# A change to a kernel

A Trainium2 kernel in raw Bass. Each change is traced through the code before it is run; then its result is given, and at the end why.

## The inputs

The reference program's inputs, by name, type and shape:

~~~text
x: float32 [1024, 512]
src: int32 [17408]
dst: int32 [17408]
edge_attr_20: float32 [17408, 20]
edge_attr_3: float32 [17408, 3]
edge_type_4: int32 [17408]
edge_weight: float32 [17408]
L0_gnn_weight: float32 [512, 512]
L0_ffn_Wq: float32 [512, 1024]
L0_ffn_bq: float32 [1024]
L0_ffn_keys: float32 [8, 2, 256, 64]
L0_ffn_w_down: float32 [65536, 512]
L0_ffn_w_up: float32 [65536, 512]
L1_gnn_W_self: float32 [512, 512]
L1_gnn_b_self: float32 [512]
L1_gnn_W_rel: float32 [4, 512, 512]
L1_gnn_b_rel: float32 [4, 512]
L1_gnn_ln1_g: float32 [512]
L1_gnn_ln1_b: float32 [512]
L1_gnn_ln2_g: float32 [512]
L1_gnn_ln2_b: float32 [512]
L1_gnn_W_ffn1: float32 [512, 1024]
L1_gnn_b_ffn1: float32 [1024]
L1_gnn_W_ffn2: float32 [1024, 512]
L1_gnn_b_ffn2: float32 [512]
L1_ffn_gate_w: float32 [8, 512]
L1_ffn_w1: float32 [8, 512, 32]
L1_ffn_b1: float32 [8, 32]
L1_ffn_w2: float32 [8, 32, 512]
L1_ffn_b2: float32 [8, 512]
L2_gnn_W_in2f_s: float32 [128, 128]
L2_gnn_W_in2f_v: float32 [128, 128]
L2_gnn_Wf1: float32 [20, 128]
L2_gnn_bf1: float32 [128]
L2_gnn_Wf2: float32 [128, 768]
L2_gnn_bf2: float32 [768]
L2_gnn_W1_s: float32 [256, 128]
L2_gnn_W1_v: float32 [256, 128]
L2_gnn_W2_s: float32 [128, 128]
L2_gnn_W2_v: float32 [128, 128]
L2_ffn_Wr: float32 [512, 8]
L2_ffn_W1: float32 [8, 512, 32]
L2_ffn_b1: float32 [8, 32]
L2_ffn_W2: float32 [8, 32, 512]
L2_ffn_b2: float32 [8, 512]
L3_gnn_W: float32 [1024, 512]
L3_gnn_b: float32 [512]
L3_ffn_Wg: float32 [512, 16]
L3_ffn_bg: float32 [16]
L3_ffn_We: float32 [16, 512, 512]
L3_ffn_be: float32 [16, 512]
~~~

## The kernel

This version passes the check below. Parts that the changes do not touch are left out, as marked.

~~~python
from contextlib import ExitStack
import math
# ... lines 3 to 8 stand in the diff
ACT = mybir.ActivationFunctionType
AX_X = mybir.AxisListType.X
P = 128
N = 1024
D = 512
NT = N // P
DC = D // P
E = 17408
EP = E // P
CH = EP + NT
SLOTS = CH * P
RS = 32
RD = 4
S_RBF, S_U, S_W, S_LO, S_OTHER = 0, 20, 23, 24, 25
D_W, D_LO, D_OTHER, D_TYPED = 0, 1, 2, 3
RBF = 20
EPS = 1e-5
ROWS = 16
PART = 4
FREED = 2
DEEP = 16
RING = 8
GROUP = EP // NT
KNOWN = 8
LEAD = 4
class Stage:
    def __init__(self, nc, tag):
        self.nc, self.tag, self.ctx, self.sems = nc, tag, ExitStack(), []
    def __enter__(self):
        return self
    def __exit__(self, *e):
        self.ctx.close()
        if self.sems:
            self.nc.clear_and_free_semaphores(self.sems)
            self.nc.all_engine_barrier(sem_only=True)
        return False
    def sb(self, name, shape, dt=F32):
        return self.ctx.enter_context(self.nc.sbuf_tensor(f"{self.tag}_{name}", shape, dt))
    def ps(self, name, shape=(P, D)):
        return self.ctx.enter_context(self.nc.psum_tensor(f"{self.tag}_{name}", list(shape), F32))
    def sem(self, name):
        self.sems.append(self.nc.alloc_semaphore(f"{self.tag}_{name}"))
        return self.sems[-1]
class Landings:
    def __init__(self, ctx, nc):
        self.sems = [ctx.enter_context(nc.semaphore(f"landed{k}")) for k in range(ROWS)]
        self.counts = [0] * ROWS
        self.scattered = [ctx.enter_context(nc.semaphore(f"scattered{u}")) for u in range(2)]
# ... lines 57 to 61 left out
class Shared:
    def __init__(self, nc, ctx):
        def sb(name, shape, dt=F32):
            return ctx.enter_context(nc.sbuf_tensor(name, shape, dt))
# ... lines 66 to 71 left out
        self.ones = sb("ones", [P, P])
        self.before = sb("before", [P, P])
# ... lines 74 to 86 left out
def make_constants(nc, c):
    with Stage(nc, "setup") as s:
        filled, made, bounded = s.sem("filled"), s.sem("made"), s.sem("bounded")
        with nc.Block() as block:
            @block.vector
            def _(dve):
                dve.memset(c.eps[:], EPS)
                dve.memset(c.ones[:], 1.0).then_inc(filled, 1)
# ... lines 95 to 97 left out
            def _(pool):
# ... lines 99 to 103 left out
                pool.affine_select(out=c.before[:], in_=c.ones[:], compare_op=ALU.is_gt, fill=0.0,
# ... lines 105 to 110 left out
def bin_edges(nc, c, a, loose_s):
    with Stage(nc, "bin") as s:
# ... lines 113 to 135 left out
        earlier, all_of = s.ps("earlier", [P, 2 * NT]), s.ps("all_of", [P, 2 * NT])
        keys_in, fields_in, padded = s.sem("keys_in"), s.sem("fields_in"), s.sem("padded")
        chain, counted, summed = s.sem("chain"), s.sem("counted"), s.sem("summed")
        cleared, x_in, squared, rooted = s.sem("cleared"), s.sem("x_in"), s.sem("squared"), s.sem("rooted")
        with nc.Block() as block:
# ... lines 141 to 161 left out
            def _(dve):
# ... lines 163 to 174 left out
                dve.sem_inc(cleared, 1)
# ... lines 176 to 182 left out
                link(dve.tensor_tensor(square[:], r, r, ALU.mult))
# ... lines 184 to 186 left out
                dve.scalar_tensor_tensor(out=rec_d[:, :, D_TYPED].bitcast(I32), in0=typ[:], scalar=float(N),
                                         in1=keys[:, 0, :], op0=ALU.mult, op1=ALU.add)
# ... lines 189 to 202 left out
                dve.tensor_tensor(r, r, length[:].unsqueeze(2).to_broadcast([P, EP, 3]), ALU.mult)
# ... lines 204 to 212 left out
                link(dve.tensor_tensor(shift[:], ends[:], chunks[:], ALU.subtract))
                link(dve.tensor_scalar(shift[:], shift[:], float(P), -1.0, ALU.mult, ALU.add))
                link(dve.tensor_tensor(shift[:].rearrange("p k b -> p (k b)"),
                                       shift[:].rearrange("p k b -> p (k b)"), earlier[:], ALU.add))
                for k in range(2):
                    for b in range(NT):
                        last = dve.scalar_tensor_tensor(out=rank[:, k, b, :], in0=rank[:, k, b, :],
                                                        scalar=shift[:, k, b:b + 1], in1=member[:, k, b, :],
                                                        op0=ALU.add, op1=ALU.mult)
# ... lines 222 to 229 left out
                dve.scalar_tensor_tensor(out=c.slot[:], in0=slot_i[:], scalar=float(CH), in1=chunk_i[:],
                                         op0=ALU.mult, op1=ALU.add)
# ... lines 232 to 244 left out
            def _(pe):
                pe.wait_ge(counted, 1)
                pe.matmul(earlier[:], c.before[:], total[:], start=True, stop=True)
                pe.matmul(all_of[:], c.ones[:], total[:], start=True, stop=True).then_inc(summed, 1)
class Scatter:
    def __init__(self, nc, c, s, order, loose, table, words):
# ... lines 251 to 254 left out
        self.copied, self.sent = s.sem("copied"), s.sem("sent")
    def copy(self, pool, g, u, first=False):
        if not first:
            pool.wait_ge(self.c.landings.scattered[u], self.base + (g - u) * (GROUP * 8))
        pool.tensor_copy(self.at[u][:], self.c.slot[:, self.order, bass.ds(g * GROUP, GROUP)])\
            .then_inc(self.copied, 1)
        pool.tensor_copy(self.recs[u][:], self.loose[:, bass.ds(g * GROUP, GROUP), :]).then_inc(self.copied, 1)
    def send(self, pool, g, u, columns):
        pool.wait_ge(self.copied, g * 2 + 2)
        pool.sem_inc(self.sent, 1)
# ... lines 265 to 267 left out
    def finish(self, pool, done):
        for u in range(2):
            pool.wait_ge(self.c.landings.scattered[u], self.base + EP // 2 * 16)
        pool.sem_inc(done, 1)
def norm(nc, c, tag, src, dst, affine=None, turned=None, columns=None, rows=None, residual=False, scatter=None):
    columns = columns or [slice(k * P, (k + 1) * P) for k in range(DC)]
    with Stage(nc, tag) as s:
# ... lines 275 to 280 left out
        stat, moment, rooted, inverted, centred, scaled, shifted, added = (s.sem(n) for n in (
            "stat", "moment", "rooted", "inverted", "centred", "scaled", "shifted", "added"))
        turned_ok, taken, stored, gains_in = s.sem("turned"), s.sem("taken"), s.sem("stored"), s.sem("gains_in")
        final = shifted if affine else centred
        with nc.Block() as block:
            if scatter:
                @block.gpsimd
                def _(pool):
                    scatter.copy(pool, 0, 0, first=True)
                    scatter.send(pool, 0, 0, range(GROUP))
            @block.sync
            def _(sp):
                if affine:
                    for k in range(2):
                        sp.dma_start(gains[:, k, :], affine[k].partition_broadcast(P)).then_inc(gains_in, 16)
# ... lines 296 to 301 left out
            def _(dve):
# ... lines 303 to 310 left out
                for t in range(NT):
                    dve.tensor_scalar(dst[:, t, :], src[:, t, :], mv[:, t, 0:1], rdev[:, t:t + 1],
                                      ALU.subtract, ALU.mult).then_inc(centred, 1)
                if affine:
                    dve.wait_ge(gains_in, 32)
                    for t in range(NT):
                        dve.wait_ge(centred, t + 1)
                        dve.tensor_tensor(dst[:, t, :], dst[:, t, :], gains[:, 0, :], ALU.mult).then_inc(scaled, 1)
# ... lines 319 to 326 left out
            def _(act):
                act.wait_ge(moment, NT)
                act.activation(dev[:], mv[:, :, 1], ACT.Sqrt, bias=c.eps[:]).then_inc(rooted, 1)
                if turned is not None:
                    for t in range(NT):
                        act.wait_ge(turned_ok, t + 1)
                        act.copy(turned[:, :, t * P:(t + 1) * P],
# ... lines 334 to 344 left out
def node_tables(nc, c, tag, weights, biases, table, scatter=None):
    R = weights.shape[0]
    with Stage(nc, tag) as s:
# ... lines 348 to 351 left out
        w_in, product, biased = s.sem("w_in"), s.sem("product"), s.sem("biased")
        stored = [s.sem(f"stored{k}") for k in range(4)]
        scattered, reloaded = s.sem("scattered_ok"), s.sem("reloaded")
        work = [(r, t) for r in range(R) for t in range(NT)]
        with nc.Block() as block:
            if scatter:
                @block.gpsimd
                def _(pool):
                    scatter.copy(pool, 1, 1, first=True)
                    scatter.send(pool, 1, 1, range(GROUP))
                    with pool.Fori(1, NT // 2) as i:
                        for u in range(2):
                            scatter.copy(pool, i * 2 + u, u)
# ... lines 365 to 367 left out
            def _(sp):
                for r in range(R):
                    sp.dma_start(w[:, r], weights[r].rearrange("(k p) d -> p k d", p=P)).then_inc(w_in, 16)
                    if biases is not None:
                        sp.dma_start(bias[:, r, :], biases[r].partition_broadcast(P)).then_inc(w_in, 16)
                for i, (r, t) in enumerate(work):
                    sp.wait_ge(biased, i + 1)
# ... lines 375 to 383 left out
            def _(pe):
                pe.wait_ge(w_in, 16 * R * (2 if biases is not None else 1))
                for i, (r, t) in enumerate(work):
                    if i >= 4:
                        pe.wait_ge(biased, i - 3)
# ... lines 389 to 393 left out
            def _(dve):
                for i, (r, t) in enumerate(work):
# ... lines 396 to 398 left out
                    if biases is not None:
                        dve.tensor_tensor(row[i % 4][:], out[i % 4][:], bias[:, r, :], ALU.add).then_inc(biased, 1)
                    else:
                        dve.tensor_copy(row[i % 4][:], out[i % 4][:]).then_inc(biased, 1)
# ... lines 403 to 407 left out
def aggregate(nc, c, tag, order, rec, index, lo, weight, table, total, degree=None, clear=False):
    with Stage(nc, tag) as s:
# ... lines 410 to 416 left out
        placed, marked, summed, added = s.sem("placed"), s.sem("marked"), s.sem("summed"), s.sem("added")
        issued, chain = s.sem("issued"), s.sem("chain")
        flat = total[:, :, :].rearrange("p t d -> p (t d)")
        LOOPS = CH // DEEP
        with nc.Block() as block:
            @block.gpsimd
            def _(pool):
                with pool.Fori(0, LOOPS) as i:
                    for h in range(DEEP // LEAD):
                        first = i * DEEP + h * LEAD
                        pool.wait_ge(summed, first + LEAD)
                        pool.tensor_copy(at[h][:], rec[:, bass.ds(first, LEAD), index].bitcast(I32))\
                            .then_inc(placed, 1)
                        pool.wait_ge(placed, i * (DEEP // LEAD) + h + 1)
                        pool.sem_inc(issued, 1)
# ... lines 432 to 437 left out
            def _(dve):
                dve.sem_inc(summed, DEEP)
                if clear:
                    dve.memset(flat, 0.0).then_inc(added, LEAD)
                else:
                    dve.sem_inc(added, LEAD)
                def one_hot(chunk, j):
                    dve.wait_ge(summed, chunk + 1)
                    low = rec[:, bass.ds(chunk, 1), lo:lo + 1].rearrange("p a b -> p (a b)")
                    if weight is None:
                        dve.tensor_scalar(hot[j][:], c.iota[:, 0:P], low, None, ALU.is_equal).then_inc(marked, 1)
                    else:
                        w = rec[:, bass.ds(chunk, 1), weight:weight + 1].rearrange("p a b -> p (a b)")
                        dve.tensor_scalar(hot[j][:], c.iota[:, 0:P], low, w,
                                          ALU.is_equal, ALU.mult).then_inc(marked, 1)
# ... lines 453 to 473 left out
                if degree is not None:
                    dve.wait_ge(summed, DEEP + CH)
                    for t in range(NT):
                        dve.scalar_tensor_tensor(out=scratch[:], in0=c.tile_of[:, order, :], scalar=float(t),
                                                 in1=deg[:], op0=ALU.is_equal, op1=ALU.mult).then_inc(chain, 1)
# ... lines 479 to 482 left out
            def _(pe):
                with pe.Fori(0, LOOPS) as i:
                    for j in range(DEEP):
                        chunk = i * DEEP + j
                        pe.wait_ge(marked, chunk + 1)
                        pe.wait_ge(added, chunk + 1)
                        if degree is not None:
                            pe.matmul(deg[:, bass.ds(chunk, 1)], hot[j][:], c.ones[:, 0:1], start=True, stop=True)
# ... lines 491 to 493 left out
def relation_update(nc, c, a, agg, degree, mixed):
    with Stage(nc, "l1u") as s:
# ... lines 496 to 499 left out
        w_in, product, read, scaled, summed, chain = (s.sem(n) for n in (
            "w_in", "product", "read", "scaled", "summed", "chain"))
        with nc.Block() as block:
            @block.sync
            def _(sp):
                sp.dma_start(w[:], a["L1_gnn_W_self"].rearrange("(k p) d -> p k d", p=P)).then_inc(w_in, 16)
                sp.dma_start(bias[:], a["L1_gnn_b_self"].partition_broadcast(P)).then_inc(w_in, 16)
# ... lines 507 to 517 left out
            def _(dve):
# ... lines 519 to 523 left out
                for t in range(NT):
# ... lines 525 to 527 left out
                    dve.scalar_tensor_tensor(out=mixed[:, t, :], in0=agg[:, t, :], scalar=rdeg[:, t:t + 1],
                                             in1=mixed[:, t, :], op0=ALU.mult, op1=ALU.add).then_inc(scaled, 1)
                    dve.wait_ge(scaled, t + 1)
                    dve.tensor_tensor(mixed[:, t, :], mixed[:, t, :], c.XL[:, t, :], ALU.add).then_inc(summed, 1)
def relation_mlp(nc, c, a, x1, x1t, out_sum):
    HC = 2 * D // P
    with Stage(nc, "l1m") as s:
# ... lines 535 to 541 left out
        w1_in, w2_in, upped, active, downed, read, summed = (s.sem(n) for n in (
            "w1_in", "w2_in", "upped", "active", "downed", "read", "summed"))
        work = [(h, n) for h in range(HC) for n in range(2)]
        with nc.Block() as block:
            @block.sync
            def _(sp):
# ... lines 548 to 550 left out
                sp.dma_start(b2[:], a["L1_gnn_b_ffn2"].partition_broadcast(P)).then_inc(w2_in, 16)
# ... lines 552 to 585 left out
def expert_mix(nc, c, tag, gate_t, w1_d, b1_d, w2_d, b2_d):
    with Stage(nc, tag) as s:
# ... lines 588 to 594 left out
        w_in, upped, active, gated, downed, added = (s.sem(n) for n in (
            "w_in", "upped", "active", "gated", "downed", "added"))
        work = [(h, n) for h in range(2) for n in range(2)]
        with nc.Block() as block:
# ... lines 599 to 630 left out
            def _(dve):
                for i, (h, n) in enumerate(work):
                    dve.wait_ge(active, i + 1)
                    part = hid[:, h, n * D:(n + 1) * D]
                    dve.tensor_tensor(part, part, wide[i][:], ALU.mult).then_inc(gated, 1)
# ... lines 636 to 638 left out
def capacity_gates(nc, c, a, gate_t):
    NE, CAP = 8, math.ceil(1.25 * N / 8)
    with Stage(nc, "cg") as s:
# ... lines 642 to 653 left out
        logits, earlier, all_of = (s.ps(n, [P, NT * NE]) for n in ("logits", "earlier", "all_of"))
        turn = [s.ps(f"turn{k}", [NE, D]) for k in range(2)]
        w_in, scored, cut, raised, chosen, counted, gates, turned, chain = (s.sem(n) for n in (
            "w_in", "scored", "cut", "raised", "chosen", "counted", "gates", "turned", "chain"))
        kept = s.sem("kept")
        def flat(t):
            return t[:].rearrange("p t e -> p (t e)")
        def over(t):
            return t.unsqueeze(2).to_broadcast([P, NT, NE])
        with nc.Block() as block:
# ... lines 664 to 667 left out
            def _(pe):
# ... lines 669 to 676 left out
                pe.matmul(all_of[:], c.ones[:], flat(taken), start=True, stop=True).then_inc(counted, 1)
# ... lines 678 to 686 left out
            def _(dve):
# ... lines 688 to 695 left out
                dve.tensor_tensor(probs[:], scores, over(top[:]), ALU.subtract).then_inc(cut, 1)
# ... lines 697 to 699 left out
                link(dve.tensor_tensor(probs[:], probs[:], over(sums[:]), ALU.mult))
# ... lines 701 to 707 left out
                for k in range(2):
                    last = dve.tensor_tensor(pick[:, k], c.iota[:, 0:NE].unsqueeze(1).to_broadcast([P, NT, NE]),
# ... lines 710 to 715 left out
                link(dve.tensor_tensor(gate[:], taken[:], probs[:], ALU.mult))
                link(dve.tensor_tensor(gate[:], gate[:], over(sums[:]), ALU.mult))
# ... lines 718 to 723 left out
                dve.scalar_tensor_tensor(out=flat(gate), in0=flat(place), scalar=float(CAP), in1=flat(gate),
                                         op0=ALU.is_lt, op1=ALU.mult).then_inc(gates, 1)
# ... lines 726 to 728 left out
def choice_gates(nc, c, a, gate_t):
    NE, CAP = 8, 64
    with Stage(nc, "eg") as s:
# ... lines 732 to 738 left out
        w_in, scored, cut, raised, chain = (s.sem(n) for n in ("w_in", "scored", "cut", "raised", "chain"))
        with nc.Block() as block:
# ... lines 741 to 756 left out
            def _(dve):
# ... lines 758 to 764 left out
                dve.tensor_scalar(top[:], top[:], -1.0, None, ALU.mult).then_inc(cut, 1)
# ... lines 766 to 768 left out
                link(dve.tensor_scalar(probs[:], probs[:], sums[:], None, ALU.mult))
# ... lines 770 to 773 left out
                link(dve.scalar_tensor_tensor(out=gate_t[:], in0=left[:], scalar=0.0, in1=probs[:],
                                              op0=ALU.is_lt, op1=ALU.mult))
def sage_update(nc, c, a, agg, degree):
    with Stage(nc, "l3u") as s:
# ... lines 778 to 783 left out
        w_in, mean, turned, taken, product, biased, clipped, chain = (s.sem(n) for n in (
            "w_in", "mean", "turned", "taken", "product", "biased", "clipped", "chain"))
        with nc.Block() as block:
            @block.sync
            def _(sp):
                sp.dma_start(w[:], a["L3_gnn_W"].rearrange("(k p) d -> p k d", p=P)).then_inc(w_in, 16)
                sp.dma_start(bias[:], a["L3_gnn_b"].partition_broadcast(P)).then_inc(w_in, 16)
            @block.tensor
            def _(pe):
# ... lines 793 to 800 left out
                for t in range(NT):
                    pe.wait_ge(taken, t + 1)
                    if t >= 4:
                        pe.wait_ge(biased, t - 3)
# ... lines 805 to 810 left out
            def _(act):
                for t in range(NT):
                    act.wait_ge(turned, t + 1)
                    act.copy(agg_t[:, :, t * P:(t + 1) * P],
                             turn[t % 2][:, :].rearrange("p (k n) -> p k n", k=DC)).then_inc(taken, 1)
            @block.vector
            def _(dve):
# ... lines 818 to 821 left out
                for t in range(NT):
                    dve.tensor_scalar(agg[:, t, :], agg[:, t, :], rdeg[:, t:t + 1], None, ALU.mult).then_inc(mean, 1)
                dve.wait_ge(w_in, 32)
                for t in range(NT):
                    dve.wait_ge(product, t + 1)
                    dve.wait_ge(turned, t + 1)
                    dve.tensor_tensor(agg[:, t, :], out[t % 4][:], bias[:], ALU.add).then_inc(biased, 1)
                    dve.wait_ge(biased, t + 1)
                    dve.scalar_tensor_tensor(out=c.X[:, t, :], in0=agg[:, t, :], scalar=0.0, in1=c.X[:, t, :],
                                             op0=ALU.max, op1=ALU.add).then_inc(clipped, 1)
def one_expert(nc, c, a):
    NE = 16
    with Stage(nc, "l3e") as s:
# ... lines 835 to 854 left out
        (w_in, base), = c.landings.take([DC + 1])
        g_in, spread, scored, cut, raised, picked, lined, product, biased, added, chain = (s.sem(n) for n in (
            "g_in", "spread", "scored", "cut", "raised", "picked", "lined", "product", "biased", "added",
            "chain"))
        with nc.Block() as block:
            @block.sync
            def _(sp):
                sp.dma_start(wg[:], a["L3_ffn_Wg"].rearrange("(k p) d -> p k d", p=P)).then_inc(g_in, 16)
                sp.dma_start(bg[:], a["L3_ffn_bg"].partition_broadcast(P)).then_inc(g_in, 16)
# ... lines 864 to 874 left out
            def _(pe):
# ... lines 876 to 881 left out
                for t in range(NT):
                    if t >= 4:
                        pe.wait_ge(biased, t - 3)
# ... lines 885 to 893 left out
            def _(dve):
# ... lines 895 to 900 left out
                link(dve.tensor_scalar(mean[:], mean[:], 1.0 / N, None, ALU.mult))
                dve.tensor_copy(mean_w[:], mean[:].unsqueeze(2).to_broadcast([P, DC, P])).then_inc(spread, 1)
# ... lines 903 to 905 left out
                dve.tensor_scalar(low[:], top[:, 0:1], -1.0, None, ALU.mult).then_inc(cut, 1)
# ... lines 907 to 910 left out
                link(dve.tensor_scalar(which[:], which[:], float(D), None, ALU.mult))
# ... lines 912 to 917 left out
                for t in range(NT):
                    dve.wait_ge(product, t + 1)
                    dve.tensor_tensor(c.XL[:, t, :], out[t % 4][:], bias[:], ALU.add).then_inc(biased, 1)
                    dve.wait_ge(biased, t + 1)
                    dve.scalar_tensor_tensor(out=c.X[:, t, :], in0=c.XL[:, t, :], scalar=gate[:], in1=c.X[:, t, :],
                                             op0=ALU.mult, op1=ALU.add).then_inc(added, 1)
HEADS, NKEYS, TOPK = 8, 256, 8
BANKS = 4
def memory_queries(nc, c, a, q):
    with Stage(nc, "m0q") as s:
# ... lines 928 to 930 left out
        w_in, product, biased = s.sem("w_in"), s.sem("product"), s.sem("biased")
        work = [(h, n) for h in range(HEADS) for n in range(2)]
        with nc.Block() as block:
# ... lines 934 to 938 left out
            def _(pe):
                pe.wait_ge(w_in, 32)
                for i, (h, n) in enumerate(work):
                    if i >= 4:
                        pe.wait_ge(biased, i - 3)
# ... lines 944 to 948 left out
            def _(act):
                act.wait_ge(w_in, 32)
                for i, (h, n) in enumerate(work):
                    act.wait_ge(product, i + 1)
                    act.activation(q[:, h, n * D:(n + 1) * D], out[i % 4][:], ACT.Identity,
                                   bias=bias[:, h:h + 1]).then_inc(biased, 1)
def memory_lookup(nc, c, a, q):
    with Stage(nc, "m0") as s:
# ... lines 957 to 977 left out
        keys_in, queried, scored, maxed, ranked = (s.sem(n) for n in ("keys_in", "queried", "scored", "maxed", "ranked"))
        steps, indexed, issued, shifted, raised = (s.sem(n) for n in ("steps", "indexed", "issued", "shifted", "raised"))
        dotted, valued, spread, used, added = (s.sem(n) for n in ("dotted", "valued", "spread", "used", "added"))
        waited, scattered, reloaded = s.sem("waited"), s.sem("scattered_ok"), s.sem("reloaded")
# ... lines 982 to 988 left out
        def over_tiles(engine, tile, before=None):
# ... lines 990 to 994 left out
        with nc.Block() as block:
# ... lines 996 to 1002 left out
            def _(act):
                def place_queries(T, p):
                    act.wait_ge(scored, T * PAIRS + p + 1)
                    for h in (2 * p, 2 * p + 1):
                        act.copy(query[h % BANKS][:], q[:, h, bass.ds(T * P, P)]).then_inc(queried, 1)
# ... lines 1008 to 1018 left out
                def tile(T, u, more):
                    for h in range(HEADS):
                        if more and h < PAIRS:
                            place_queries(T + 1, h)
                        spread_values(T, h)
                        if more and h == PAIRS + 1:
# ... lines 1025 to 1030 left out
            def _(pe):
# ... lines 1032 to 1048 left out
                def tile(T, u, more):
                    for h in range(HEADS):
                        if more and h < PAIRS:
# ... lines 1052 to 1058 left out
            def _(pool):
                def tile(T, u, more):
                    pool.wait_ge(indexed, T + 1)
                    pool.sem_inc(issued, 1)
                    scatter.copy(pool, T, u)
                    for h in range(HEADS):
                        scatter.send(pool, T, u, range(GROUP)[3 * h:3 * h + 3])
                        for first in range(0, TOPK, FREED):
                            pool.wait_ge(used, (T * HEADS + h) * TOPK + first + FREED)
                            pool.sem_inc(issued, 1)
# ... lines 1069 to 1077 left out
            def _(dve):
                dve.sem_inc(scored, 2)
                dve.sem_inc(ranked, 2)
                dve.sem_inc(spread, ROWS)
                dve.sem_inc(used, ROWS)
                dve.sem_inc(added, 2)
                def rank(T, p):
                    heads = [(h, k) for h in (2 * p, 2 * p + 1) for k in range(2)]
                    dve.wait_ge(scored, 2 + T * PAIRS + p + 1)
                    dve.sem_inc(waited, 1)
# ... lines 1088 to 1091 left out
                    dve.sem_inc(waited, 1)
# ... lines 1093 to 1095 left out
                def choose(T, u):
# ... lines 1097 to 1104 left out
                    link(dve.tensor_tensor(pairs[:], vals[:, :, 0, :].unsqueeze(3).to_broadcast(full),
                                           vals[:, :, 1, :].unsqueeze(2).to_broadcast(full), ALU.add))
                    dve.sem_inc(waited, 1)
# ... lines 1108 to 1110 left out
                    dve.sem_inc(waited, 1)
# ... lines 1112 to 1118 left out
                    dve.tensor_tensor(score[:], score[:], norms[:].unsqueeze(2).to_broadcast([P, HEADS, TOPK]),
                                      ALU.subtract).then_inc(shifted, 1)
                    link(dve.tensor_copy(half_no[:], half_at[:]))
                    wide = [P, 2 * HEADS * TOPK, TOPK]
                    link(dve.tensor_tensor(same[:].rearrange("p a n m -> p (a n) m"),
                                           c.iota[:, 0:TOPK].unsqueeze(1).to_broadcast(wide),
                                           half_no[:].rearrange("p a n -> p (a n)").unsqueeze(2).to_broadcast(wide),
                                           ALU.is_equal))
                    for k in range(2):
                        part = same[:, k].rearrange("p (h n) m -> p h n m", h=HEADS)
                        last = dve.tensor_tensor(part, part, key_no[:, :, k, :].unsqueeze(2).to_broadcast(full), ALU.mult)
                    link(last)
                    link(dve.tensor_reduce(chosen[:], same[:], AX_X, ALU.add))
                    dve.scalar_tensor_tensor(out=memory[u][:], in0=chosen[:, 0, :], scalar=float(NKEYS),
                                             in1=chosen[:, 1, :], op0=ALU.mult, op1=ALU.add).then_inc(indexed, 1)
                    for _ in range(STEPS - 4 - done[0]):
                        dve.sem_inc(steps, 1)
                        done[0] += 1
                def softmax(T, u):
# ... lines 1138 to 1143 left out
                    link(STEPS - 1, dve.tensor_tensor(share[u][:], score[:],
                                                      norms[:].unsqueeze(2).to_broadcast([P, HEADS, TOPK]), ALU.mult))
                    dve.sem_inc(steps, 1)
                def weigh(T, u, h):
                    for part in range(PARTS):
# ... lines 1149 to 1151 left out
                        for k in range(PART):
                            dve.wait_ge(landed[first + k][0], landed[first + k][1] + (T * (HEADS // 2) + h // 2 + 1) * 16)
                            last = dve.scalar_tensor_tensor(out=rows[first + k][:, 0:D], in0=c.XL[:, bass.ds(T, 1), :]
                                                            .rearrange("p a d -> p (a d)"), scalar=1.0,
                                                            in1=rows[first + k][:, 0:D], op0=ALU.mult, op1=ALU.mult,
# ... lines 1157 to 1160 left out
                        dve.scalar_tensor_tensor(out=value[place][:], in0=inner[place][:], scalar=0.0,
                                                 in1=share[u][:, h, part * PART:(part + 1) * PART],
                                                 op0=ALU.max, op1=ALU.mult).then_inc(valued, 1)
# ... lines 1164 to 1167 left out
                def tile(T, u, more):
                    for h in range(HEADS):
                        if more and 1 <= h <= PAIRS:
                            rank(T + 1, h - 1)
                        if more and h == PAIRS + 1:
                            choose(T + 1, 1 - u)
                        weigh(T, u, h)
                        if more and h == PAIRS + 1:
# ... lines 1176 to 1180 left out
                softmax(0, 0)
                over_tiles(dve, tile)
LOG2 = math.log(2.0)
Y0 = 1.0 / math.sqrt(4.0 * math.pi)
Y1 = math.sqrt(3.0 / (4.0 * math.pi))
QUAD = 4
BODY = 16
MADE = 4
AHEAD = 3
def vector_node_rows(nc, c, a):
    with Stage(nc, "t0") as s:
        w = s.sb("w", [P, 2, P])
        row = [s.sb(f"row{k}", [P, D]) for k in range(4)]
        out = [s.ps(f"out{k}") for k in range(4)]
        w_in, product, scaled = s.sem("w_in"), s.sem("product"), s.sem("scaled")
        stored = [s.sem(f"stored{k}") for k in range(4)]
        with nc.Block() as block:
            @block.sync
            def _(sp):
                sp.dma_start(w[:, 0, :], a["L2_gnn_W_in2f_s"]).then_inc(w_in, 16)
                sp.dma_start(w[:, 1, :], a["L2_gnn_W_in2f_v"]).then_inc(w_in, 16)
                for t in range(NT):
                    sp.wait_ge(scaled, t + 1)
                    sp.dma_start(c.rows[t * P:(t + 1) * P, :], row[t % 4][:]).then_inc(stored[t % 4], 16)
                for k in range(4):
                    sp.wait_ge(stored[k], 16 * (NT // 4))
            @block.tensor
            def _(pe):
                pe.wait_ge(w_in, 32)
                for t in range(NT):
                    if t >= 4:
                        pe.wait_ge(scaled, t - 3)
                    for k in range(DC):
                        last = pe.matmul(out[t % 4][:, k * P:(k + 1) * P], c.XLT[:, k, t * P:(t + 1) * P],
                                         w[:, min(k, 1), :], start=True, stop=True)
                    last.then_inc(product, 1)
            @block.scalar
            def _(act):
                for t in range(NT):
                    act.wait_ge(product, t + 1)
                    if t >= 4:
                        act.wait_ge(stored[t % 4], 16 * (t // 4))
                    act.mul(row[t % 4][:], out[t % 4][:], 1.0 / math.sqrt(P)).then_inc(scaled, 1)
def vector_messages(nc, c, a, total):
    Q, SA, SB, VA, VB = (k * P for k in (0, 1, 2, 3, 6))
    QUADS = BODY // QUAD
    with Stage(nc, "t2") as s:
# ... lines 1228 to 1234 stand in the diff
        above = [s.sb(f"above{b}", [P, D]) for b in range(QUADS)]
        hid = [s.sb(f"hid{b}", [P, D]) for b in range(QUADS)]
# ... lines 1237 to 1243 stand in the diff
        fps = [s.ps(f"fps{j}") for j in range(2)]
# ... lines 1245 to 1255 stand in the diff
        def over_bodies(engine, body):
            with engine.Fori(0, CH // BODY - 1) as i:
                body(i, True)
            body(CH // BODY - 1, False)
        with nc.Block() as block:
            @block.sync
            def _(sp):
# ... lines 1263 to 1269 stand in the diff
                    pool.wait_ge(summed, g * QUAD + 1)
                    pool.tensor_copy(at[h][:], c.rec_s[:, bass.ds(g * QUAD, QUAD), S_OTHER].bitcast(I32))\
                        .then_inc(placed, 1)
                def gather(g, h, k):
                    pool.wait_ge(placed, g + 1)
                    pool.wait_ge(summed, g * QUAD + k + 1)
                    pool.sem_inc(issued, 1)
                    pool.indirect_dma_start(rows[h * QUAD + k][:], None, c.rows[0:N, :],
                                            bass.IndirectOffsetOnAxis(ap=at[h][:, k:k + 1], axis=0))\
# ... lines 1279 to 1289 stand in the diff
                        b = j // QUAD + 1
                        if more or b < QUADS:
                            if j % QUAD == 0:
                                indices(i * QUADS + b, b % 2)
                            gather(i * QUADS + b, b % 2, j % QUAD)
                        vectors(i, j)
                indices(0, 0)
                for k in range(QUAD):
                    gather(0, 0, k)
                over_bodies(pool, body)
            @block.scalar
            def _(act):
                def attributes(g, b):
                    act.wait_ge(turned, g + 1)
                    act.sem_inc(waited, 1)
                    act.copy(attr[b % 2][:], c.rec_s[:, bass.ds(g * QUAD, QUAD), S_RBF:S_RBF + RBF]).then_inc(attr_ok, 1)
                def attributes_turned(g):
                    act.wait_ge(turned, 2 + g + 1)
                    act.copy(attr_t[:], turn[0:RBF, :]).then_inc(attr_t_ok, 1)
                def hidden(g, b):
                    act.wait_ge(pre_ok, g + 1)
                    act.wait_ge(hid_ok, g + 1)
                    act.activation(size[b][:], pre[:], ACT.Abs, bias=bf1[:]).then_inc(sized, 1)
                    act.activation(above[b][:], pre[:], ACT.Relu, bias=bf1[:]).then_inc(aboved, 1)
                    act.wait_ge(sized, g + 1)
                    act.activation(size[b][:], size[b][:], ACT.Exp, scale=-1.0).then_inc(raised, 1)
                def logarithm(g, b):
                    act.wait_ge(raised, g + 1)
                    act.activation(size[b][:], size[b][:], ACT.Ln, bias=c.ones[:, 0:1]).then_inc(logged, 1)
                def first_product(i, j):
                    slot = j % RING
                    act.wait_ge(outer, i * BODY + j + 1)
                    act.wait_ge(landed[slot][0], rows_in(i, j))
# ... lines 1323 to 1328 stand in the diff
                    act.sem_inc(waited, 1)
                    for i in range(3):
                        last = act.mul(mess[k][:, VA + i * P:VA + (i + 1) * P], mess[k][:, Q:Q + P],
                                       c.rec_s[:, bass.ds(q, 1), S_U + i:S_U + i + 1].rearrange("p a b -> p (a b)"))
                    last.then_inc(scaled, 1)
                def body(i, more):
                    for j in range(BODY):
                        if j < BODY - 1:
                            first_product(i, j + 1)
# ... lines 1338 to 1343 stand in the diff
                            if j % AHEAD == 0:
                                attributes(g, b)
                            elif j % AHEAD == 1:
                                attributes_turned(g)
                            else:
                                hidden(g, b)
                        elif more:
                            b = j - AHEAD * QUADS
                            logarithm((i + 1) * QUADS + b, b)
                for b in range(QUADS):
                    attributes(b, b)
                    attributes_turned(b)
                    hidden(b, b)
# ... lines 1357 to 1362 stand in the diff
                def turn_attributes(g, b, first=False):
                    pe.wait_ge(attr_ok, g + 1)
                    if not first:
                        pe.wait_ge(attr_t_ok, g)
                    for j in range(QUAD):
                        last = pe.transpose(turn[0:RBF, j * P:(j + 1) * P], attr[b % 2][:, j, :], c.ident[:])
                    last.then_inc(turned, 1)
                def hidden(g):
                    pe.wait_ge(attr_t_ok, g + 1)
                    pe.wait_ge(aboved, g + 1)
                    pe.matmul(pre[:], wf1[:], attr_t[:], start=True, stop=True).then_inc(pre_ok, 1)
                def sum_up(q, j):
                    k = j % MADE
                    pe.wait_ge(marked, q + 1)
                    pe.wait_ge(added, q + 1)
                    pe.wait_ge(outer, MADE + q + 1)
                    pe.wait_ge(vectored, q + 1)
                    pe.wait_ge(scaled, q + 1)
                    pe.matmul(part[j % 2][:, 0:D], hot[k][:], mess[k][:, P:P + D], start=True, stop=True)
                    pe.matmul(part[j % 2][:, D:2 * D], hot[k][:], mess[k][:, P + D:P + 2 * D], start=True, stop=True)\
                        .then_inc(summed, 1)
# ... lines 1384 to 1392 stand in the diff
                        if more and b < QUADS and j % AHEAD == 1:
                            turn_attributes(g, b)
                        if more and b < QUADS and j % AHEAD == 2:
                            hidden(g)
                        if j < BODY - 1:
                            filter_at(i, j + 1)
                        elif more:
# ... lines 1400 to 1405 stand in the diff
                filter_at(0, 0)
                over_bodies(pe, body)
            @block.vector
# ... lines 1409 to 1415 stand in the diff
                dve.sem_inc(hid_ok, QUADS)
                def hidden(g, b):
                    dve.wait_ge(logged, g + 1)
                    dve.wait_ge(aboved, g + 2)
                    dve.scalar_tensor_tensor(out=hid[b][:], in0=above[b][:], scalar=-LOG2, in1=size[b][:],
                                             op0=ALU.add, op1=ALU.add).then_inc(hid_ok, 1)
                def one_hot(i, j):
                    q, k = i * BODY + j, j % MADE
                    dve.wait_ge(summed, RING - MADE + q + 1)
                    dve.tensor_scalar(hot[k][:], c.iota[:, 0:P],
                                      c.rec_s[:, bass.ds(q, 1), S_LO:S_LO + 1].rearrange("p a b -> p (a b)"),
                                      c.rec_s[:, bass.ds(q, 1), S_W:S_W + 1].rearrange("p a b -> p (a b)"),
                                      ALU.is_equal, ALU.mult).then_inc(marked, 1)
                def message(i, j, more):
                    q, k, slot = i * BODY + j, j % MADE, j % RING
                    node, m = rows[slot], mess[k]
                    def dot(d):
# ... lines 1433 to 1453 stand in the diff
                    dve.wait_ge(added, 2 + q)
                    there = flat[:, bass.ds(tile * (2 * D), 2 * D)]
                    dve.tensor_tensor(there, there, part[j % 2][:], ALU.add).then_inc(added, 1)
                def body(i, more):
                    for j in range(BODY):
                        message(i, j, more or j < BODY - 1)
                        if j > 0:
                            add(i, j - 1, tiles)
                        if j % KNOWN == 0:
                            tiles = tiles_of(nc, c, dve, 0, i * BODY + j)
                        if more and j > AHEAD * QUADS:
                            b = j - AHEAD * QUADS - 1
                            hidden((i + 1) * QUADS + b, b)
# ... lines 1467 to 1473 stand in the diff
                over_bodies(dve, body)
def vector_update(nc, c, a, total):
    with Stage(nc, "t3") as s:
        w1 = s.sb("w1", [P, 2, 2, P])
        w2 = s.sb("w2", [P, 2, P])
        sums_t = s.sb("sums_t", [P, 8, N])
        size = s.sb("size", [P, N])
        mid = s.sb("mid", [P, 4, N])
        turn = [s.ps(f"turn{k}") for k in range(2)]
        first = [s.ps(f"first{k}") for k in range(2)]
        second = [s.ps(f"second{k}") for k in range(2)]
        w_in, w_ok, turned, taken, one, copied, sized, clipped, raised, logged, mid_ok, two, added, chain = (
            s.sem(n) for n in ("w_in", "w_ok", "turned", "taken", "one", "copied", "sized", "clipped", "raised",
                               "logged", "mid_ok", "two", "added", "chain"))
        kinds = [(0, 1)] + [(2 + i, 5 + i) for i in range(3)]
        scales = [(Y0 / 16, Y1 / math.sqrt(3.0) / 16), (Y1 / 16, Y0 / 16)]
        work = [(o, n) for o in range(4) for n in range(2)]
        with nc.Block() as block:
            @block.sync
            def _(sp):
                sp.dma_start(w1[:, 0], a["L2_gnn_W1_s_t"]).then_inc(w_in, 16)
                sp.dma_start(w1[:, 1], a["L2_gnn_W1_v_t"]).then_inc(w_in, 16)
                sp.dma_start(w2[:, 0], a["L2_gnn_W2_s"]).then_inc(w_in, 16)
                sp.dma_start(w2[:, 1], a["L2_gnn_W2_v"]).then_inc(w_in, 16)
            @block.tensor
            def _(pe):
                for i in range(NT * 2):
                    if i >= 2:
                        pe.wait_ge(taken, i - 1)
                    for k in range(4):
                        col = (i % 2 * 4 + k) * P
                        last = pe.transpose(turn[i % 2][:, k * P:(k + 1) * P], total[:, i // 2, col:col + P], c.ident[:])
                    last.then_inc(turned, 1)
                pe.wait_ge(w_ok, 6)
                pe.wait_ge(taken, NT * 2)
                for i, (o, n) in enumerate(work):
                    if i >= 2:
                        pe.wait_ge(copied, i - 1)
                    for k in range(2):
                        last = pe.matmul(first[i % 2][:], w1[:, min(o, 1), k, :],
                                         sums_t[:, kinds[o][k], n * D:(n + 1) * D], start=k == 0, stop=k == 1)
                    last.then_inc(one, 1)
                pe.wait_ge(copied, len(work))
                pe.wait_ge(mid_ok, 1)
                for t in range(NT):
                    if t >= 2:
                        pe.wait_ge(added, 2 * (t - 1))
# ... lines 1521 to 1525 left out
            def _(act):
# ... lines 1527 to 1531 left out
                for i in range(NT * 2):
                    act.wait_ge(turned, i + 1)
                    act.copy(sums_t[:, i % 2 * 4:i % 2 * 4 + 4, i // 2 * P:(i // 2 + 1) * P],
                             turn[i % 2][:].rearrange("p (k n) -> p k n", k=4)).then_inc(taken, 1)
                for i, (o, n) in enumerate(work):
                    act.wait_ge(one, i + 1)
                    act.copy(mid[:, o, n * D:(n + 1) * D], first[i % 2][:]).then_inc(copied, 1)
                    if i == 1:
                        act.wait_ge(copied, 2)
# ... lines 1541 to 1544 left out
                act.activation(size[:], size[:], ACT.Ln, bias=c.ones[:, 0:1]).then_inc(logged, 1)
# ... lines 1546 to 1639 left out
def layouts(i, np):
# ... lines 1641 to 1661 left out
    o["L2_gnn_bf2_t"] = by_kind(i["L2_gnn_bf2"])
# ... lines 1663 to 1682 left out
~~~

## The check

Each version is built for the chip and then run in the instruction-level simulator with its race detector on. The run must end, and the outputs must be finite and agree with the reference within bounds. A version can fail by a data race, a semaphore race, a deadlock, NaN or inf, wrong values, a read of memory that it has not written, or a refusal by the build. The simulator fills memory that was never written with NaN and refuses most reads of bytes that still belong to an earlier tile.

## Change 1, to the kernel above

~~~diff
--- before.py
+++ after.py
@@ -3,6 +3,7 @@
 import concourse.bass as bass
 from concourse import mybir
 F32 = mybir.dt.float32
+BF16 = mybir.dt.bfloat16
 I32 = mybir.dt.int32
 U32 = mybir.dt.uint32
 ALU = mybir.AluOpType
@@ -1228,7 +1229,10 @@
         wf1 = s.sb("wf1", [RBF, P])
         bf1 = s.sb("bf1", [P, 1])
         wf2 = s.sb("wf2", [P, D])
-        bf2 = s.sb("bf2", [P, D])
+        bf2 = s.sb("bf2", [1, D])
+        bf2_part = s.sb("bf2_part", [1, 3, D], BF16)
+        bf2_rows = s.sb("bf2_rows", [3, D], BF16)
+        ones = s.sb("ones", [3, P], BF16)
         attr = [s.sb(f"attr{k}", [P, QUAD, RBF]) for k in range(2)]
         attr_t = s.sb("attr_t", [RBF, D])
         size = [s.sb(f"size{b}", [P, D]) for b in range(QUADS)]
@@ -1237,7 +1241,7 @@
         at = [s.sb(f"at{h}", [P, QUAD], I32) for h in range(2)]
         rows = [s.sb(f"rows{j}", [P, D]) for j in range(RING)]
         hot = [s.sb(f"hot{j}", [P, P]) for j in range(MADE)]
-        filt = [s.sb(f"filt{j}", [P, D]) for j in range(MADE)]
+        filt = [s.sb(f"filt{j}", [P, P]) for j in range(MADE)]
         along = [s.sb(f"along{j}", [P, P]) for j in range(MADE)]
         mess = [s.sb(f"mess{j}", [P, 9 * P]) for j in range(MADE)]
         turn, pre = s.ps("turn"), s.ps("pre")
@@ -1245,11 +1249,12 @@
         part = [s.ps(f"part{j}", [P, 2 * D]) for j in range(2)]
         w_in, attr_ok, turned, attr_t_ok, pre_ok, sized, logged, aboved, hid_ok = (s.sem(n) for n in (
             "w_in", "attr_ok", "turned", "attr_t_ok", "pre_ok", "sized", "logged", "aboved", "hid_ok"))
-        placed, issued, marked, filtered, biased = (s.sem(n) for n in (
-            "placed", "issued", "marked", "filtered", "biased"))
+        placed, issued, marked, filtered, copied = (s.sem(n) for n in (
+            "placed", "issued", "marked", "filtered", "copied"))
         landed = c.landings.take([CH // RING] * RING)
         dots, mixed, scaled, outer, vectored, begun, summed, added, raised, waited = (s.sem(n) for n in (
             "dots", "mixed", "scaled", "outer", "vectored", "begun", "summed", "added", "raised", "waited"))
+        split, parted = s.sem("split"), s.sem("parted")
         flat = total[:, :, :].rearrange("p t d -> p (t d)")
         def rows_in(i, j):
             return landed[j % RING][1] + (i * (BODY // RING) + j // RING + 1) * 16
@@ -1263,7 +1268,11 @@
                 sp.dma_start(wf1[:], a["L2_gnn_Wf1"]).then_inc(w_in, 16)
                 sp.dma_start(bf1[:], a["L2_gnn_bf1_t"]).then_inc(w_in, 16)
                 sp.dma_start(wf2[:], a["L2_gnn_Wf2_t"]).then_inc(w_in, 16)
-                sp.dma_start(bf2[:], a["L2_gnn_bf2_t"].partition_broadcast(P)).then_inc(w_in, 16)
+                sp.dma_start(bf2[:], a["L2_gnn_bf2_t"].partition_broadcast(1)).then_inc(w_in, 16)
+                sp.wait_ge(split, 6)
+                for k in range(3):
+                    sp.dma_start(bf2_rows[k:k + 1, :], bf2_part[:, k, :]).then_inc(parted, 16)
+                sp.wait_ge(parted, 48)
             @block.gpsimd
             def _(pool):
                 def indices(g, h):
@@ -1279,11 +1288,11 @@
                         .then_inc(landed[h * QUAD + k][0], 16)
                 def vectors(i, j):
                     k, slot = j % MADE, j % RING
-                    pool.wait_ge(biased, 2 + i * BODY + j + 1)
+                    pool.wait_ge(copied, 2 + i * BODY + j + 1)
                     pool.wait_ge(landed[slot][0], rows_in(i, j))
                     pool.tensor_tensor(mess[k][:, VB:VB + 3 * P].rearrange("p (a f) -> p a f", a=3),
                                        rows[slot][:, P:4 * P].rearrange("p (a f) -> p a f", a=3),
-                                       filt[k][:, 3 * P:4 * P].unsqueeze(1).to_broadcast([P, 3, P]),
+                                       filt[k][:].unsqueeze(1).to_broadcast([P, 3, P]),
                                        ALU.mult).then_inc(vectored, 1)
                 def body(i, more):
                     for j in range(BODY):
@@ -1323,6 +1332,10 @@
                     act.sem_inc(waited, 1)
                     act.mul(along[j % MADE][:], rows[slot][:, P:2 * P],
                             c.rec_s[:, bass.ds(i * BODY + j, 1), S_U:S_U + 1].rearrange("p a b -> p (a b)")).then_inc(begun, 1)
+                def copy_filter(q, j):
+                    act.wait_ge(filtered, q + 1)
+                    act.wait_ge(marked, q + 1)
+                    act.copy(filt[j % MADE][:], fps[j % 2][:, 3 * P:4 * P]).then_inc(copied, 1)
                 def scale(q, j):
                     k = j % MADE
                     act.wait_ge(mixed, q + 1)
@@ -1338,6 +1351,8 @@
                         elif more:
                             first_product(i + 1, 0)
                         scale(i * BODY + j, j)
+                        if more or j < BODY - 1:
+                            copy_filter(i * BODY + j + 1, j + 1)
                         if more and j < AHEAD * QUADS:
                             b = j // AHEAD
                             g = (i + 1) * QUADS + b
@@ -1357,6 +1372,7 @@
                 for b in range(QUADS):
                     logarithm(b, b)
                 first_product(0, 0)
+                copy_filter(0, 0)
                 over_bodies(act, body)
             @block.tensor
             def _(pe):
@@ -1384,9 +1400,11 @@
                 def filter_at(i, j):
                     if j % QUAD == 0:
                         pe.wait_ge(hid_ok, QUADS + i * QUADS + j // QUAD + 1)
-                    pe.wait_ge(biased, i * BODY + j + 1)
+                    pe.wait_ge(copied, i * BODY + j + 1)
+                    pe.wait_ge(outer, MADE - 2 + i * BODY + j + 1)
                     pe.matmul(fps[j % 2][:], hid[j // QUAD][:, j % QUAD * P:(j % QUAD + 1) * P], wf2[:],
-                              start=True, stop=True).then_inc(filtered, 1)
+                              start=True, stop=False)
+                    pe.matmul(fps[j % 2][:], ones[:], bf2_rows[:], start=False, stop=True).then_inc(filtered, 1)
                 def body(i, more):
                     for j in range(BODY):
                         g, b = (i + 1) * QUADS + j // AHEAD, j // AHEAD
@@ -1400,6 +1418,7 @@
                             filter_at(i + 1, 0)
                         sum_up(i * BODY + j, j)
                 pe.wait_ge(w_in, 64)
+                pe.wait_ge(parted, 48)
                 for b in range(QUADS):
                     turn_attributes(b, b, first=b == 0)
                     hidden(b)
@@ -1409,7 +1428,7 @@
             def _(dve):
                 dve.memset(flat, 0.0).then_inc(added, 2)
                 dve.sem_inc(summed, RING)
-                dve.sem_inc(biased, 2)
+                dve.sem_inc(copied, 2)
                 dve.sem_inc(outer, MADE)
                 dve.sem_inc(turned, 2)
                 dve.sem_inc(aboved, 1)
@@ -1433,21 +1452,19 @@
                         dve.scalar_tensor_tensor(out=along[k][:], in0=node[:, (d + 1) * P:(d + 2) * P],
                                                  scalar=c.rec_s[:, bass.ds(q, 1), S_U + d:S_U + d + 1].rearrange("p a b -> p (a b)"),
                                                  in1=along[k][:], op0=ALU.mult, op1=ALU.add).then_inc(dots, 1)
-                    dve.wait_ge(filtered, q + 1)
-                    dve.tensor_tensor(filt[k][:], fps[j % 2][:], bf2[:], ALU.add).then_inc(biased, 1)
                     dve.wait_ge(landed[slot][0], rows_in(i, j))
                     dve.wait_ge(begun, q + 1)
                     dot(1)
-                    dve.wait_ge(biased, 2 + q + 1)
+                    dve.wait_ge(filtered, q + 1)
                     dve.tensor_tensor(m[:, Q:Q + 2 * P].rearrange("p (a f) -> p a f", a=2),
-                                      filt[k][:, 0:2 * P].rearrange("p (a f) -> p a f", a=2),
+                                      fps[j % 2][:, 0:2 * P].rearrange("p (a f) -> p a f", a=2),
                                       node[:, 0:P].unsqueeze(1).to_broadcast([P, 2, P]), ALU.mult).then_inc(mixed, 1)
                     dve.wait_ge(dots, q * 2 + 1)
                     dot(2)
                     if more:
                         one_hot(i, j + 1)
                     dve.wait_ge(dots, q * 2 + 2)
-                    dve.tensor_tensor(m[:, SB:SB + P], along[k][:], filt[k][:, 2 * P:3 * P], ALU.mult).then_inc(outer, 1)
+                    dve.tensor_tensor(m[:, SB:SB + P], along[k][:], fps[j % 2][:, 2 * P:3 * P], ALU.mult).then_inc(outer, 1)
                 def add(i, j, tiles):
                     q, tile = i * BODY + j, tiles[j % KNOWN]
                     dve.wait_ge(summed, RING + q + 1)
@@ -1467,7 +1484,14 @@
                     add(i, BODY - 1, tiles)
                     if more:
                         hidden((i + 1) * QUADS + QUADS - 1, QUADS - 1)
+                dve.memset(ones[:], 1.0).then_inc(split, 1)
                 dve.wait_ge(w_in, 64)
+                for k in range(3):
+                    dve.tensor_copy(bf2_part[:, k, :], bf2[:]).then_inc(split, 1)
+                    if k < 2:
+                        dve.wait_ge(split, 1 + 2 * k + 1)
+                        dve.tensor_tensor(bf2[:], bf2[:], bf2_part[:, k, :], ALU.subtract).then_inc(split, 1)
+                        dve.wait_ge(split, 1 + 2 * k + 2)
                 for b in range(QUADS):
                     hidden(b, b)
                 one_hot(0, 0)
~~~

### Trace

1. The diff, hunk by hunk.
   - Header: new name `BF16`.
   - Buffers: `bf2` becomes [1, D]. New are `bf2_part` [1, 3, D] bf16, `bf2_rows` [3, D] bf16 and `ones` [3, P] bf16. `filt` becomes [P, P].
   - Semaphores: `biased` becomes `copied`; `split` and `parted` are new.
   - SP: one-row bias load, then three SBUF-to-SBUF copies after `split` 6.
   - Pool `vectors`: waits on `copied` and reads `filt[k][:]`.
   - ACT: new `copy_filter` reads `fps[j % 2][:, 3P:4P]`. It is called in the prologue and after each `scale`.
   - PE `filter_at`: waits on `copied` and `outer`, then runs two matmuls into `fps[j % 2]`. The prologue waits on `parted`.
   - DVE: seeds `copied` by 2, splits the bias, and `message` reads `fps` directly for `mixed` and `outer`.

2. Bias split. `memset(ones)` takes `split` to 1. For k=0 the copy gives 2, the wait is 1+0+1=2, the subtract gives 3, and the wait is 3. For k=1 the copy gives 4 (wait 4) and the subtract gives 5 (wait 5). For k=2 the copy gives 6. SP waits for 6, the exact total, so all three rows and `ones` are complete. Each read-after-write on DVE has its semaphore, which the Trainium skill requires on that engine. `bf2` itself is covered by `w_in` 64, from four DMAs of 16.

3. `bf2_rows`: three DMAs of 16 on `parted`, and both waits are for 48, the full total, so no partial count can pass. PE reads `ones` and `bf2_rows` only after that, and `ones` is ordered through `split`. No unwritten byte is read.

4. Operands. The bias matmul has K=3, M=128, N=512, with bf16 on both sides and both operands at partition 0. The first matmul starts the group and the second has `start=False`, so it adds onto bits the first one set. The output is one bank. Banks total 1+1+2+4=8, unchanged. On DVE, `mixed` and `outer` each have one PSUM input beside one SBUF input, which is legal. Three bf16 parts carry about 24 bits of the bias, so values hold.

5. Could PE overwrite `fps` too early? `filter_at` for chunk q waits `copied` ≥ q+1. With the seed of 2, that means copies through q-2 are done. It also waits `outer` ≥ 4-2+q+1 = q+3. With the seed of 4, that means messages through q-2 are done. At q=0 these are 1 and 3, met by the seeds; at q=2 they are 3 and 5, so copy 0 and outer 0; at q=143 they are 144 and 146, so item 141. `mixed` precedes `outer` on strictly FIFO DVE. Both readers have left the bank before the write.

6. Could ACT overwrite `filt[q % 4]` while Pool reads it for q-4? `copy_filter` waits `marked` ≥ q+1. `one_hot(q)` waits `summed` ≥ 8-4+q+1 = q+5, so `sum_up(q-4)` is done, and that waited `vectored` ≥ q-3. The old product was read. Closed by the `marked` wait.

7. Does the `copied` seed from DVE race with ACT's increments? `copy_filter(0)` waits `marked` 1, which DVE raises after `dve.sem_inc(copied, 2)`. Pool's first wait is 3, so seed plus copy 0. Each count has one meaning.

8. Can the new waits form a cycle? ACT at body step j waits for `filtered` of j+1, which PE issues in its own step j, before `sum_up(j)`. At j=1 PE first does `turn_attributes`, needing the `attr_ok` that ACT raised at j=0. At j=2 PE's `hidden(g)` needs the `attr_t_ok` that ACT raised at j=1. At j=15 `filter_at(i+1, 0)` needs `hid` b=0, which DVE makes at j=13 from ACT's logarithm at j=12. `one_hot(q+1)` stands in `message(q)` after `mixed(q)`, and needs `sum_up(q-3)`. In the last body `more` is false at j=15, so there is no 145th copy. The prologue has `filter_at(0, 0)` and `one_hot(0, 0)`. No cycle appears in the printed lines.

9. Who touches bank `fps[j % 2]` after `filtered` reaches q+1? Two engines do. DVE runs `dve.wait_ge(filtered, q + 1)` and reads columns 0:2P for `mixed`, then 2P:3P for `outer`. ACT runs `act.wait_ge(filtered, q + 1)`, `act.wait_ge(marked, q + 1)` and reads 3P:4P. `fps[j]` is [P, 512] fp32, 2 KiB per partition: one bank, all four quadrants. Before the change only DVE read it, copying everything to `filt`.

10. Is the pair ordered by some other wait? Take q=1. ACT runs `first_product(1)`, `scale(0)`, `copy_filter(1)`. `scale(0)` waits `mixed` ≥ 1, the previous chunk, so it says nothing about `mixed(1)`. `marked` ≥ 2 comes from `one_hot(1)`, issued inside `message(0)`, before `message(1)`. So ACT need not follow DVE's reads of bank 1. In the other direction, `mixed(1)` waits `landed`, `begun` ≥ 2 and `filtered` ≥ 2. `begun` is raised by `first_product(1)`, ahead of the copy on ACT. No DVE line before `outer(1)` waits for `copied`. Both reads are released by the same `filtered` increment. At q=0 it is the same: `copy_filter(0)` and `message(0)` share `filtered` 1. The middle chunk q=72 repeats it on bank 0.

11. Does disjointness of columns, or both sides being reads, excuse it? The Trainium skill's PSUM page says two engines on one bank and quadrant collide, ScalarE read against VectorE read included, at disjoint columns too, and that hardware does not arbitrate. The readers then mostly get wrong data. So the pair needs an order, and steps 9 and 10 find none.

12. Weighing. The bias split, the `filt` reuse, the PE rewrite and the wait graph all close. What remains is the unordered ACT and DVE access to one `fps` bank, present from the first chunk on. The forecast is a PSUM bank conflict between `copy_filter` and `mixed` or `outer`. The residual doubt is whether the detector counts two reads of different columns; if it does not, the version passes.

Verdict before the run: it fails with a data race (chance of passing: 31 in 100).

### Result

The version failed with a data race.

~~~text
PsumBankConflict: PSUM bank conflict (core 0): Activation READ(t2_fps0) and the earlier DVE READ(t2_fps0) both use PSUM bank 2, partitions 0-31, and nothing orders them: the earlier instruction is DVE instruction #2208 and engine Activation is only synchronized with DVE instructions through #2206.
Prior Instruction I-11882 : DVE TensorTensor wait:S[t2_filtered]>=R[DVE_tmp_11869] out=[dt.float32@t2_mess0_set:[[1152, 128], [1, 256]]] in=[dt.float32@t2_fps0_set:[[512, 128], [1, 256]], dt.float32@t2_rows0_set:[[512, 128], [0, 2], [1, 128]]] op=AluOpType.mult  update:S[t2_mixed]++1
Current Instruction I-10432 : ACT TensorCopy wait:S[t2_marked]>=1 out=[dt.float32@t2_filt0_set:[[128, 128], [1, 128]]] in=[dt.float32@t2_fps0_set+384:[[512, 128], [1, 128]]]  update:S[t2_copied]++1
~~~

## Trying a fix

Step 10 found this fault: DVE #2208 is `mixed(0)` reading `t2_fps0`, and the Activation read at +384 is `copy_filter(0)`, with DVE known only through #2206. Making DVE wait for `copied` before `mixed` orders both DVE reads after the copy.

~~~diff
--- before.py
+++ after.py
@@ -1457,4 +1457,5 @@
                     dot(1)
                     dve.wait_ge(filtered, q + 1)
+                    dve.wait_ge(copied, 2 + q + 1)
                     dve.tensor_tensor(m[:, Q:Q + 2 * P].rearrange("p (a f) -> p a f", a=2),
                                       fps[j % 2][:, 0:2 * P].rearrange("p (a f) -> p a f", a=2),
~~~

With the seed of 2, `copied` at q+3 means that copy q is complete, so `mixed(q)` and `outer(q)` follow it. The copy needs `marked` q+1, raised in `message(q - 1)` or the prologue, and stands before the `logarithm` of its ACT step, so no cycle appears. The opposite order would deadlock at the last `hidden` of a body. Left-out waits and the numerics of the bias, not yet reached, remain the risk. Chance of passing: 88 in 100.

The patched version passed the check.

The run confirms that `copied` before `mixed` cures the fault: the simulator passes, though the patched version was not run on a chip. The kept `filtered` wait is now implied by `copied` but harmless. What is given up is any overlap of ACT's copy with DVE's `mixed` and `outer` of that chunk. `copy_filter` could wait for `outer` instead, but only if moved behind `logarithm`; that order was not run.

## Why change 1 failed

The deciding rule is in the message and on the Trainium skill's PSUM page: ScalarE and VectorE reads of one bank and quadrant collide, even at disjoint columns. The passing kernel had DVE alone read `fps`, in the removed add into `filt`, and `biased` told PE when to rewrite it.

On a chip, overlapping reads would raise `PSUM_COLLISION` and mostly return wrong data; not run.

The trace in hindsight. The forecast was right. Step 10 decided it: it followed `marked`, `mixed` and `begun` and found no order in either direction, and it named chunk 0, where the message falls. Step 11 supplied the bank rule. The doubt in step 12, whether two reads of different columns count, is settled: the detector refuses the pair.

Recounted: `split` ends at 6, `parted` at 48, the banks total 8, and q=143 gives 144 and 146, so item 141. Step 1 is loose in one place: `copy_filter` does not follow the last `scale`, as step 8 itself says.

Step 8 claims only the printed lines. The patched version passes with the bias split, the `filt` reuse and the other waits of steps 2 to 8 unchanged. The trace named no second fault, and the run showed none.

To carry over. When a change makes a second engine access a PSUM bank in the same quadrant as another engine, check that waits order the two against each other, not only each against the matmul that writes the bank. Disjoint columns and read-only access do not excuse the pair.
